# A change to a kernel

A Trainium2 kernel in Tile for eight cores. Each change is traced through the code before it is run; then its result is given, and at the end why.

## The inputs

From the reference program:

~~~python
kernel_name = 'mk_cond_seq_d1_seqx_r2_1c16f7'
~~~

The reference program's inputs, by name, type and shape, before any split over the cores:

~~~text
x: bfloat16 [16, 512, 512]
condB_gatescore: bfloat16 [16]
L0_cond_Wq: bfloat16 [512, 512]
L0_cond_bq: bfloat16 [512]
L0_cond_Wk: bfloat16 [512, 512]
L0_cond_bk: bfloat16 [512]
L0_cond_Wv: bfloat16 [512, 512]
L0_cond_bv: bfloat16 [512]
L0_cond_Wo: bfloat16 [512, 512]
L0_cond_bo: bfloat16 [512]
L0_cond_W1: bfloat16 [512, 2048]
L0_cond_b1: bfloat16 [2048]
L0_cond_W2: bfloat16 [2048, 512]
L0_cond_b2: bfloat16 [512]
L0_cond_gamma1: bfloat16 [512]
L0_cond_beta1: bfloat16 [512]
L0_cond_gamma2: bfloat16 [512]
L0_cond_beta2: bfloat16 [512]
~~~

## The kernel

This version passes the check below.

~~~python
from concourse import mybir
import concourse.bass as bass
import concourse.tile as tile
from concourse.masks import make_identity
from concourse.libnrt import PhysicalAddress, get_dma_mask_from_physical, logical_to_physical_core_id
BF = mybir.dt.bfloat16
F32 = mybir.dt.float32
I32 = mybir.dt.int32
ALU = mybir.AluOpType
ACT = mybir.ActivationFunctionType
AX = mybir.AxisListType
P = 128
T = 512
C = 512
H = 16
DH = 32
FF = 2048
NB = 2
NT = 4
KC = 4
KF = 16
EPS = 1e-5
SCALE = 1.0 / (32.0 ** 0.5)
BOUND = 60.0
SPLIT = 6
TINY = 2.0 ** -64
OFF = (0, 512, 896, 1152)
WID = (512, 384, 256, 128)
def input_shard_spec():
    ax = ("core_a", "core_b", "hbm")
    return {"x": (ax, None, None), "condB_gatescore": (ax,)}
def kernel(tc, ins, outs):
    nc = tc.nc
    W = {k[len("L0_cond_"):]: v for k, v in ins.items() if k.startswith("L0_cond_")}
    x_in, g_in = ins["x"], ins["condB_gatescore"]
    out = outs[0]
    with (
        tc.sbuf_pool(name="const", bufs=1) as cp,
        tc.sbuf_pool(name="wts", bufs=1) as wp,
        tc.sbuf_pool(name="act", bufs=1) as ap_,
        tc.sbuf_pool(name="work", bufs=2) as wk,
        tc.sbuf_pool(name="small", bufs=4) as sm,
        tc.psum_pool(name="ps_m", bufs=3) as ps_m,
        tc.psum_pool(name="ps_c", bufs=1) as ps_c,
    ):
        at_cm = tc.sbuf_pool(name="attn", bufs=1)
        at = at_cm.__enter__()
        ps_s_cm = tc.psum_pool(name="ps_s", bufs=2)
        ps_s = ps_s_cm.__enter__()
        order = tc.manual_schedule(engines={mybir.EngineType.PE, mybir.EngineType.Pool,
                                         mybir.EngineType.DVE, mybir.EngineType.Activation})
        order.__enter__()
        xs = [[ap_.tile([P, C], BF, name=f"x{b}{i}") for i in range(NT)] for b in range(NB)]
        for i in range(NT):
            nc.sync.dma_start(out=xs[0][i][:], in_=x_in[0, i * P:(i + 1) * P, :])
        rows = {}
        def load_vecs(names, eng):
            n = sum(c for _, c in names)
            vec = cp.tile([n, P], BF, name=f"vec{names[0][0]}")
            colv = cp.tile([P, n], F32, name=f"col{names[0][0]}")
            r0 = 0
            for nme, c in names:
                eng.dma_start(out=vec[r0:r0 + c, :], in_=W[nme].rearrange("(r p) -> r p", p=P))
                rows[nme] = (colv, r0)
                r0 += c
            def to_cols():
                pt = ps_m.tile([P, 512], BF, name="pm")
                nc.tensor.transpose(pt[:, 0:n], vec[:], ident[0:n, 0:n])
                nc.vector.tensor_copy(colv[:], pt[:, 0:n])
            return to_cols
        epsc = cp.tile([P, 1], F32, name="epsc")
        nc.vector.memset(epsc[:], EPS)
        dm = cp.tile([P, 1], F32, name="dm")
        nc.scalar.activation(dm[:], epsc[:], ACT.Sqrt)
        cols1 = load_vecs((("gamma1", 4), ("beta1", 4)), nc.gpsimd)
        gate = cp.tile([P, NB], BF, name="gate")
        nc.gpsimd.dma_start(out=gate[:], in_=g_in[:].partition_broadcast(P))
        def load_w(nme, kc, n, eng):
            t = (at if nme in ("Wq", "Wk", "Wv") else wp).tile([P, kc, n], BF, name=f"w_{nme}")
            eng.dma_start(out=t[:], in_=W[nme].rearrange("(k p) n -> p k n", p=P))
            return t
        bvb = cp.tile([P, C], BF, name="bvb")
        Wv = load_w("Wv", KC, C, nc.sync)
        nc.sync.dma_start(out=bvb[:], in_=W["bv"][:].partition_broadcast(P))
        colsq = load_vecs((("bq", 4), ("bk", 4)), nc.sync)
        Wq = load_w("Wq", KC, C, nc.sync)
        Wk = load_w("Wk", KC, C, nc.sync)
        for i in range(NT):
            nc.sync.dma_start(out=xs[1][i][:], in_=x_in[1, i * P:(i + 1) * P, :])
        bob = cp.tile([P, C], BF, name="bob")
        nc.sync.dma_start(out=bob[:], in_=W["bo"][:].partition_broadcast(P))
        b2b = cp.tile([P, C], BF, name="b2b")
        nc.sync.dma_start(out=b2b[:], in_=W["b2"][:].partition_broadcast(P))
        cols2 = load_vecs((("gamma2", 4), ("beta2", 4), ("b1", 16)), nc.sync)
        Wo = load_w("Wo", KC, C, nc.sync)
        W1 = load_w("W1", KC, FF, nc.sync)
        W2 = load_w("W2", KF, C, nc.sync)
        ident = cp.tile([P, P], BF, name="ident")
        make_identity(nc, ident[:])
        nhalf = cp.tile([P, 1], F32, name="nhalf")
        nc.vector.memset(nhalf[:], -0.5)
        sel = cp.tile([P, 4], BF, name="sel")
        nc.vector.memset(sel[:], 0.0)
        for hh in range(4):
            nc.vector.memset(sel[32 * hh:32 * hh + 32, hh:hh + 1], 1.0)
        ones = cp.tile([P, P], BF, name="ones")
        nc.vector.memset(ones[:], 1.0)
        def col(nme, k):
            t, r0 = rows[nme]
            return t[:, r0 + k:r0 + k + 1]
        gf = cp.tile([P, NB], F32, name="gf")
        omg = cp.tile([P, NB], F32, name="omg")
        QT = [at.tile([P, KC, T], BF, name=f"QT{b}") for b in range(NB)]
        KT = [at.tile([P, KC, T], BF, name=f"KT{b}") for b in range(NB)]
        V = [at.tile([P, NT, H, DH + 1], BF, name=f"V{b}") for b in range(NB)]
        ctx = [at.tile([P, NT, H, DH], BF, name=f"ctx{b}") for b in range(NB)]
        for b in range(NB):
            nc.gpsimd.memset(V[b][:, :, :, DH:DH + 1], 1.0)
        def ln_stats(src, on_act=False):
            st = sm.tile([P, 6], F32, name="bn_st")
            nc.vector.bn_stats(st[:], src)
            mv = sm.tile([P, 2], F32, name="bn_mv")
            nc.vector.bn_aggr(mv[:], st[:])
            ve = sm.tile([P, 1], F32, name="bn_ve")
            rs = sm.tile([P, 1], F32, name="bn_rs")
            if on_act:
                nc.scalar.activation(ve[:], mv[:, 1:2], ACT.Sqrt, bias=epsc[:])
            else:
                nc.gpsimd.tensor_scalar(ve[:], mv[:, 1:2], EPS, None, ALU.add)
                nc.gpsimd.tensor_tensor(rs[:], ve[:], nhalf[:], ALU.pow)
            def norm(dst):
                nc.vector.tensor_scalar(dst, src, mv[:, 0:1], rs[:], ALU.subtract, ALU.mult)
            norm.rec = lambda: nc.vector.reciprocal(rs[:], ve[:])
            return norm
        def transpose_chunks(srcs, gname, bname, dst):
            def mk(k):
                def f():
                    p = ps_m.tile([P, 512], BF, name="pm")
                    for i in range(NT):
                        nc.tensor.transpose(p[:, i * P:(i + 1) * P], srcs[i][:, k * P:(k + 1) * P], ident[:])
                    nc.vector.tensor_scalar(dst[:, k, :], p[:], col(gname, k), col(bname, k), ALU.mult, ALU.add)
                return f
            return [mk(k) for k in range(KC)]
        safe = {b: [] for b in range(NB)}
        bad_i = {}
        def qkv_chunks(b):
            st = {}
            st["norms"] = []
            st["xn"] = []
            def ln_st(i):
                st["norms"].append(ln_stats(xs[b][i][:], on_act=(b == 0)))
            def ln_rc(i):
                st["norms"][i].rec()
            def ln_nm(i):
                t = wk.tile([P, C], BF, name="xn", bufs=5)
                st["norms"][i](t[:])
                st["xn"].append(t)
                if b == 1 and i == NT - 1:
                    st["hT"] = wk.tile([P, KC, T], BF, name="hT", bufs=2)
                    st["tr"] = transpose_chunks(st["xn"], "gamma1", "beta1", st["hT"])
            def tr_tile(i, part):
                if part:
                    return tr_evac(i)
                if i == 0:
                    st["hT"] = wk.tile([P, KC, T], BF, name="hT", bufs=2)
                pd = ps_m.tile([P, 512], BF, name="pm")
                pa_ = ps_s.tile([P, 2, 512], F32, name="s")
                pa = pa_[:, 0, 0:256].bitcast(BF)
                src = [pd[:, 0:P], pd[:, P:2 * P], pa[:, 0:P], pa[:, P:2 * P]]
                for k in range(KC):
                    nc.tensor.transpose(src[k], st["xn"][i][:, k * P:(k + 1) * P], ident[:])
                st["trs", i] = src
            def tr_evac(i):
                dst = st["hT"]
                src = st["trs", i]
                for k in range(KC):
                    d = dst[:, k, i * P:(i + 1) * P]
                    if k > 1:
                        nc.scalar.activation(d, src[k], ACT.Identity, bias=col("beta1", k), scale=col("gamma1", k))
                    else:
                        nc.vector.tensor_scalar(d, src[k], col("gamma1", k), col("beta1", k), ALU.mult, ALU.add)
            pend = []
            groups = ((0,), (1, 2, 3)) if b == 0 else ((0, 1), (2, 3))
            nrms = {}
            def sel_mm():
                which, g, sq = pend.pop(0)
                gs = next(x for x in groups if g in x)
                if gs not in nrms:
                    if b == 0:
                        if "nb" not in st:
                            st["nb"] = ps_s.tile([P, 2, 512], F32, name="s")
                        w = NT * 2 * 4 * len(gs)
                        nrms[gs] = st["nb"][:, groups.index(gs), 0:w].rearrange("p (i w h) -> p i w h", i=NT, w=2)
                    else:
                        nrms[gs] = ps_m.tile([P, NT, 2, 4 * len(gs)], F32, name="pm")[:]
                h0 = 4 * gs.index(g)
                for i in range(NT):
                    nc.tensor.matmul(nrms[gs][:, i, which, h0:h0 + 4], lhsT=sq[:, i * P:(i + 1) * P], rhs=sel[:],
                                     start=True, stop=True)
            def qk(which, g):
                Wm, bn, dst = ((Wq, "bq", QT[b]), (Wk, "bk", KT[b]))[which]
                hT = st["hT"]
                p = ps_m.tile([P, 512], F32, name="pm")
                for k in range(KC):
                    nc.tensor.matmul(p[:], lhsT=Wm[:, k, g * P:(g + 1) * P], rhs=hT[:, k, :],
                                     start=(k == 0), stop=(k == KC - 1))
                    yield
                if b == 0:
                    nc.scalar.activation(dst[:, g, :], p[:], ACT.Identity, bias=col(bn, g))
                else:
                    nc.vector.tensor_scalar(dst[:, g, :], p[:], col(bn, g), None, ALU.add)
                sq = at.tile([P, T], BF, name="sq", bufs=5)
                if b == 0 and which:
                    nc.scalar.activation(sq[:], p[:], ACT.Square, bias=col(bn, g))
                else:
                    nc.vector.tensor_tensor(sq[:], dst[:, g, :], dst[:, g, :], ALU.mult)
                if b == 0 and len(pend) == 2:
                    sel_mm()
                pend.append((which, g, sq))
            def check(gs):
                lo = {}
                def check1():
                    while pend and pend[0][1] in gs:
                        sel_mm()
                    nmx = sm.tile([P, 1], F32, name="nmx")
                    nc.vector.tensor_reduce(nmx[:], nrms[gs], AX.XYZ, ALU.max)
                    bad = sm.tile([P, 1], BF, name="nbad")
                    nc.vector.tensor_scalar(bad[:], nmx[:], BOUND / SCALE, None, ALU.is_gt)
                    lo["bad"] = bad
                def check2():
                    if b == 0:
                        pc = ps_c.tile([P, 512], F32, name="c")[:, 0:1]
                    else:
                        pc = ps_m.tile([P, 512], F32, name="pm")[:, 0:1]
                    nc.tensor.matmul(pc, lhsT=ones[:], rhs=lo["bad"][:], start=True, stop=True)
                    ss = cp.tile([P, 1], F32, name=f"safe{b}{gs[0]}")
                    nc.vector.tensor_scalar(ss[:], pc, 0.5, TINY, ALU.is_lt, ALU.max)
                    safe[b].append((gs, ss))
                    kt = KT[b][:, gs[0]:gs[-1] + 1, :]
                    nc.vector.tensor_scalar(kt, kt, ss[:], None, ALU.mult)
                    bi = cp.tile([1, 1], I32 if gs[-1] == 3 else F32, name=f"bad{b}{gs[0]}")
                    if b in bad_i:
                        nc.vector.tensor_scalar(bi[:], pc[0:1], 0.5, bad_i[b][:], ALU.is_gt, ALU.add)
                    else:
                        nc.vector.tensor_scalar(bi[:], pc[0:1], 0.5, None, ALU.is_gt)
                    bad_i[b] = bi
                return [check1, check2]
            def v(i, pool=None):
                hT = st["hT"]
                p = ps_c.tile([P, 512], F32, name="c") if pool else ps_m.tile([P, 512], F32, name="pm")
                for k in range(KC):
                    nc.tensor.matmul(p[:], lhsT=hT[:, k, i * P:(i + 1) * P], rhs=Wv[:, k, :],
                                     start=(k == 0), stop=(k == KC - 1))
                    yield
                nc.vector.tensor_tensor(V[b][:, i, :, 0:DH], p[:].rearrange("p (h d) -> p h d", h=H),
                                        bvb[:].rearrange("p (h d) -> p h d", h=H), ALU.add)
            def each(fn, n=NT):
                return [(lambda i=i: fn(i)) for i in range(n)]
            return dict(vc=lambda i: v(i, 1), st=each(ln_st), rc=each(ln_rc), nm=each(ln_nm), trt=[(lambda p, i=i: tr_tile(i, p)) for i in range(NT)], tr=each(lambda k: st["tr"][k]()), v=each(v),
                        qk=[(lambda w=w, g=g: qk(w, g)) for g in range(4) for w in range(2)],
                        ck=[check(gs) for gs in groups])
        last_exp = [None]
        mask_q = []
        def flush_masks():
            while mask_q:
                mask_q.pop(0)()
        def after(inst, prev, why):
            tc.add_manual_dep(inst.ins, prev.ins.name,
                              mybir.DependencyInfo(mybir.DependencyClass.NoSync, mybir.DependencyReason.SCHED_ONLY),
                              reason=why)
        def attn_ops(b):
            pts = {}
            def score(p_, unit):
                g, pr = divmod(p_, 2)
                if unit[0] == 0:
                    pts[p_] = at.tile([P, 2, 1280], BF, name="pT", bufs=3)
                pt_ = pts[p_]
                s = ps_s.tile([P, 2, 512], F32, name="s")
                o0 = OFF[unit[0]]
                w = sum(WID[j] for j in unit)
                for j in unit:
                    for hh in range(2):
                        q = 32 * (2 * pr + hh)
                        o = OFF[j] - o0
                        nc.tensor.matmul(s[:, hh, o:o + WID[j]],
                                         lhsT=KT[b][q:q + 32, g, j * P:(j + 1) * P],
                                         rhs=QT[b][q:q + 32, g, j * P:T],
                                         start=True, stop=True)
                e = nc.scalar.activation(pt_[:, :, o0:o0 + w], s[:, :, 0:w], ACT.Exp, scale=SCALE)
                last_exp[0] = e
                def masks():
                    for j in unit:
                        blk = pt_[:, :, OFF[j]:OFF[j] + P]
                        nc.gpsimd.affine_select(out=blk, in_=blk, compare_op=ALU.is_ge, fill=0.0, base=0,
                                                pattern=[[0, 2], [1, P]], channel_multiplier=-1)
                mask_q.append(masks)
            def av(p_):
                g, pr = divmod(p_, 2)
                pt_ = pts.pop(p_)
                c = ps_c.tile([P, 512], F32, name="c")[:, 0:264].rearrange("p (a b d) -> p a b d", a=NT, b=2)
                h0 = 4 * g + 2 * pr
                for i in range(NT):
                    for hh in range(2):
                        for j in range(i + 1):
                            o = OFF[j] + (i - j) * P
                            nc.tensor.matmul(c[:, i, hh, :], lhsT=pt_[:, hh, o:o + P], rhs=V[b][:, j, h0 + hh, :],
                                             start=(j == 0), stop=(j == i))
                r = sm.tile([P, NT, 2, 1], F32, name="rl")
                nc.vector.reciprocal(r[:], c[:, :, :, DH:DH + 1])
                nc.vector.tensor_tensor(ctx[b][:, :, h0:h0 + 2, :], c[:, :, :, 0:DH],
                                        r[:].broadcast_to([P, NT, 2, DH]), ALU.mult)
            return score, av
        def exact_block(b, qk, g, hh, i):
            q, kw = 32 * hh, (i + 1) * P
            s = ps_m.tile([P, 512], F32, name="pm")
            nc.tensor.matmul(s[:, 0:kw], lhsT=qk[q:q + 32, 0, i * P:(i + 1) * P], rhs=qk[q:q + 32, 1, 0:kw],
                             start=True, stop=True)
            sb = at.tile([P, 512], F32, name="ex_s", bufs=1)
            nc.vector.tensor_scalar(sb[:, 0:kw], s[:, 0:kw], SCALE, None, ALU.mult)
            nc.gpsimd.affine_select(out=sb[:, i * P:kw], in_=sb[:, i * P:kw], compare_op=ALU.is_ge,
                                    fill=-1.0e38, base=0, pattern=[[-1, P]], channel_multiplier=1)
            m = sm.tile([P, 1], F32, name="ex_m")
            nc.vector.tensor_reduce(m[:], sb[:, 0:kw], AX.X, ALU.max)
            nc.vector.tensor_scalar(sb[:, 0:kw], sb[:, 0:kw], m[:], -1.0e4, ALU.subtract, ALU.max)
            pe = at.tile([P, 512], BF, name="ex_p", bufs=1)
            nc.scalar.activation(pe[:, 0:kw], sb[:, 0:kw], ACT.Exp)
            pt = ps_m.tile([P, 512], BF, name="pm")
            for j in range(i + 1):
                nc.tensor.transpose(pt[:, j * P:(j + 1) * P], pe[:, j * P:(j + 1) * P], ident[:])
            pts = at.tile([P, 512], BF, name="ex_t", bufs=1)
            nc.vector.tensor_copy(pts[:, 0:kw], pt[:, 0:kw])
            c = ps_m.tile([P, 512], F32, name="pm")
            for j in range(i + 1):
                nc.tensor.matmul(c[:, 0:DH + 1], lhsT=pts[:, j * P:(j + 1) * P],
                                 rhs=V[b][:, j, bass.ds(4 * g + hh, 1), :].rearrange("p a d -> p (a d)"),
                                 start=(j == 0), stop=(j == i))
            r = sm.tile([P, 1], F32, name="ex_r")
            nc.vector.reciprocal(r[:], c[:, DH:DH + 1])
            nc.vector.tensor_scalar(ctx[b][:, i, bass.ds(4 * g + hh, 1), :].rearrange("p a d -> p (a d)"),
                                    c[:, 0:DH], r[:], None, ALU.mult)
        def exact_attn(b):
            rv = nc.values_load(bad_i[b][:], min_val=0, max_val=2)
            with tc.If(rv > 0, preferred_fallthrough_block=False):
                inv = sm.tile([P, 4], F32, name="ex_i")
                for gs, ss in safe[b]:
                    for g in gs:
                        nc.vector.reciprocal(inv[:, g:g + 1], ss[:])
                with tc.For_i(0, 4, 1) as g:
                    qk = at.tile([P, 2, T], BF, name="ex_qk", bufs=1)
                    nc.vector.tensor_copy(qk[:, 0:1, :], QT[b][:, bass.ds(g, 1), :])
                    nc.vector.tensor_tensor(qk[:, 1:2, :], KT[b][:, bass.ds(g, 1), :],
                                            inv[:, bass.ds(g, 1)].unsqueeze(2).broadcast_to([P, 1, T]), ALU.mult)
                    for hh in range(4):
                        for i in range(NT):
                            exact_block(b, qk, g, hh, i)
        rr = {}
        h2T = {}
        def oproj_chunks(b):
            st = {"xn": []}
            def init():
                st["cT"] = wk.tile([P, KC, T], BF, name="cT", bufs=1)
            def p_gates():
                nc.gpsimd.tensor_copy(gf[:], gate[:])
                nc.gpsimd.tensor_scalar(omg[:], gf[:], -1.0, 1.0, ALU.mult, ALU.add)
            def p_gb():
                gb = wk.tile([P, C], F32, name="gb", bufs=1)
                nc.gpsimd.tensor_scalar(gb[:], b2b[:], gf[:, b:b + 1], None, ALU.mult)
                st["gb"] = gb
            def p_xb(i):
                xb = wk.tile([P, C], F32, name="xb", bufs=4)
                nc.gpsimd.tensor_tensor(xb[:], xs[b][i][:], bob[:], ALU.add)
                st.setdefault("xb", []).append(xb)
            def p_mul(i):
                r_ = wk.tile([P, C], F32, name="rr", bufs=8)
                nc.gpsimd.tensor_scalar(r_[:], xs[b][i][:], omg[:, b:b + 1], None, ALU.mult)
                rr[b, i] = r_
            def p_add(i):
                nc.gpsimd.tensor_tensor(rr[b, i][:], rr[b, i][:], st["gb"][:], ALU.add)
            def each(fn):
                return [(lambda i=i: fn(i)) for i in range(NT)]
            prep = dict(gates=p_gates, gb=[p_gb], xb=each(p_xb), mul=each(p_mul), add=each(p_add))
            def tr(i):
                p = ps_m.tile([P, 512], BF, name="pm")
                src = ctx[b][:, i].rearrange("p h d -> p (h d)")
                for k in range(KC):
                    nc.tensor.transpose(p[:, k * P:(k + 1) * P], src[:, k * P:(k + 1) * P], ident[:])
                d = st["cT"][:, :, i * P:(i + 1) * P]
                if b == 0 and i % 2:
                    nc.scalar.copy(d, p[:].rearrange("p (k t) -> p k t", k=KC))
                else:
                    nc.vector.tensor_copy(d, p[:].rearrange("p (k t) -> p k t", k=KC))
            def mm(i):
                xb = st["xb"][i]
                p = ps_m.tile([P, 512], F32, name="pm")
                for k in range(KC):
                    nc.tensor.matmul(p[:], lhsT=st["cT"][:, k, i * P:(i + 1) * P], rhs=Wo[:, k, :],
                                     start=(k == 0), stop=(k == KC - 1))
                    yield
                t = wk.tile([P, C], F32, name="x1", bufs=8)
                nc.vector.tensor_tensor(t[:], p[:], xb[:], ALU.add)
                st.setdefault("x1", []).append(t)
                st.setdefault("norms", []).append(ln_stats(t[:]))
                if i > 0:
                    norm(i - 1)
            def norm(i):
                n = wk.tile([P, C], BF, name="xn", bufs=5)
                st["norms"][i](n[:])
                st["xn"].append(n)
            def ln2_end():
                norm(NT - 1)
                h2T[b] = wk.tile([P, KC, T], BF, name="hT", bufs=2)
                st["tr"] = transpose_chunks(st["xn"], "gamma2", "beta2", h2T[b])
            def resid():
                for i in range(NT):
                    nc.vector.scalar_tensor_tensor(rr[b, i][:], st["x1"][i][:], gf[:, b:b + 1], rr[b, i][:],
                                                   ALU.mult, ALU.add)
            trs = [(lambda i=i: tr(i)) for i in range(NT)]
            mms = [(lambda i=i: mm(i)) for i in range(NT)]
            t2 = [(lambda k=k: st["tr"][k]()) for k in range(KC)]
            return init, prep, trs, mms + [ln2_end], t2, resid
        gT = {0: [], 1: []}
        bulks = []
        ps_f = [None]
        def ff1_chunk(b, f, bulk):
            if f % 4 == 0:
                gT[b].append(wk.tile([P, 4, T], BF, name="gT", bufs=6))
            gt = gT[b][f // 4]
            if bulk:
                p = ps_m.tile([P, 512], F32, name="pm")[:]
            else:
                p = ps_f[0].tile([P, 512], F32, name="f")[:]
            for k in range(KC):
                nc.tensor.matmul(p, lhsT=W1[:, k, f * P:(f + 1) * P], rhs=h2T[b][:, k, :],
                                 start=(k == 0), stop=(k == KC - 1))
                yield
            if bulk:
                nc.vector.tensor_scalar(gt[:, f % 4, :], p, col("b1", f), None, ALU.add)
                if f % 4 == 3:
                    bulks.append(gt)
            else:
                e = nc.scalar.activation(gt[:, f % 4, :], p, ACT.Gelu, bias=col("b1", f))
                after(e, last_exp[0], "act table order")
        osb = {}
        def ff2_chunk(b, i):
            o = xs[b][i]
            p = ps_m.tile([P, 512], F32, name="pm")
            for f in range(KF):
                nc.tensor.matmul(p[:], lhsT=gT[b][f // 4][:, f % 4, i * P:(i + 1) * P], rhs=W2[:, f, :],
                                 start=(f == 0), stop=(f == KF - 1))
            nc.vector.scalar_tensor_tensor(o[:], p[:], gf[:, b:b + 1], rr[b, i][:], ALU.mult, ALU.add)
            osb[b, i, 0, C] = o
        def ff2_part(b, i, c0, n):
            o = ap_.tile([P, n], BF, name=f"o{b}{i}{c0}")
            p = ps_m.tile([P, 512], F32, name="pm")
            cs = slice(c0, c0 + n)
            for f in range(KF):
                nc.tensor.matmul(p[:, 0:n], lhsT=gT[b][f // 4][:, f % 4, i * P:(i + 1) * P], rhs=W2[:, f, cs],
                                 start=(f == 0), stop=(f == KF - 1))
            nc.vector.scalar_tensor_tensor(o[:], p[:, 0:n], gf[:, b:b + 1], rr[b, i][:, cs], ALU.mult, ALU.add)
            osb[b, i, c0, n] = o
        def run(fn):
            g_ = fn()
            if g_ is not None:
                for _ in g_:
                    pass
        def stream(fns):
            for fn in fns:
                g_ = fn()
                if g_ is not None:
                    yield from g_
                else:
                    yield
        def pump(st_, n):
            for _ in range(n):
                next(st_, None)
        q0, q1 = qkv_chunks(0), qkv_chunks(1)
        init0, prep0, tr0, mm0, t20, resid0 = oproj_chunks(0)
        init1, prep1, tr1, mm1, t21, resid1 = oproj_chunks(1)
        ops = [attn_ops(b) for b in range(NB)]
        def score(n, unit):
            if n < 16:
                ops[n // 8][0](n % 8, unit)
        def av(n):
            if n >= 0:
                ops[n // 8][1](n % 8)
        def vx(n):
            flush_masks()
            score(n, (2, 3))
            score(n + 1, (0,))
        def vy(n):
            flush_masks()
            score(n + 1, (1,))
            av(n - 1)
        zt = at.tile([P, T], BF, name="sq", bufs=5)
        nc.vector.memset(zt[:], 0.0)
        warm = ps_c.tile([P, 512], F32, name="c")
        def warmup(n):
            for _ in range(n):
                nc.tensor.matmul(warm[:, 0:128], lhsT=zt[:, 0:P],
                                 rhs=zt[:, 0:128], start=True, stop=True)
        warmup(30)
        st_, rc_, nm_, tt_, v_ = q0["st"], q0["rc"], q0["nm"], q0["trt"], q0["v"]
        st_[0]()
        st_[1]()
        rc_[0]()
        nm_[0]()
        rc_[1]()
        st_[2]()
        cols1()
        nm_[1]()
        tt_[0](0)
        tt_[0](1)
        st_[3]()
        rc_[2]()
        nm_[2]()
        tt_[1](0)
        tt_[1](1)
        rc_[3]()
        warmup(6)
        v0 = stream([v_[0]])
        pump(v0, 4)
        nm_[3]()
        tt_[2](0)
        tt_[2](1)
        pump(v0, 1)
        v1_ = stream([lambda: q0["vc"](1)])
        pump(v1_, 4)
        tt_[3](0)
        tt_[3](1)
        pump(v1_, 1)
        run(v_[2])
        colsq()
        prep0["gates"]()
        for f_ in prep0["mul"]:
            f_()
        nc.scalar.activation(dm[:], epsc[:], ACT.Exp)
        ln1 = q1["st"] + q1["nm"]
        xb0 = prep0["xb"]
        cka, ckb = q0["ck"]
        for i, f in enumerate(q0["qk"]):
            run(f)
            if i > 3:
                xb0.pop(0)()
            if i in (3, 5):
                cka[(i - 3) // 2]()
            if i > 1:
                ln1.pop(0)()
        ln1.pop(0)()
        run(v_[3])
        ckb[0]()
        ln1.pop(0)()
        cols2()
        (ckc, ckd), v_ = q1["ck"], q1["v"]
        dense = stream(q1["qk"] + v_)
        pool_work = prep0["gb"] + prep0["add"]
        xb1 = prep1["xb"]
        def bg(lst):
            if lst:
                lst.pop(0)()
        score(0, (0,))
        score(0, (1,))
        for f_ in q1["tr"]:
            f_()
        ckb[1]()
        pump(dense, 3)
        for n in range(7):
            vx(n)
            pump(dense, 3)
            if n == 3:
                ckc[0]()
            vy(n)
            pump(dense, 3 if n == 6 else 2)
            if n == 3:
                ckc[1]()
            bg(pool_work)
        for n in (7, 8):
            vx(n)
            pump(dense, 2)
            if n == 7:
                ckd[0]()
            vy(n)
            pump(dense, 2 if n == 7 else 100)
            if n == 7:
                ckd[1]()
        vx(9)
        exact_attn(0)
        init0()
        tr0[0]()
        tr0[1]()
        vy(9)
        tr0[2]()
        tr0[3]()
        for n in (10, 11):
            vx(n)
            run(mm0[2 * n - 20])
            vy(n)
            run(mm0[2 * n - 19])
        mm0[4]()
        vx(12)
        vy(12)
        bg(xb1)
        NBULK = 8
        f1 = stream(t20 + [(lambda f=f: ff1_chunk(0, f, True)) for f in range(NBULK)])
        vx(13)
        pump(f1, 4)
        vy(13)
        pump(f1, 3)
        bg(xb1)
        for n in (14, 15):
            vx(n)
            pump(f1, 3)
            vy(n)
            pump(f1, 3)
            bg(xb1)
        av(15)
        ps_s_cm.__exit__(None, None, None)
        ps_f_cm = tc.psum_pool(name="ps_f", bufs=4, reuse_waits="tile")
        ps_f[0] = ps_f_cm.__enter__()
        pump(f1, 100)
        for gt in bulks:
            e = nc.scalar.activation(gt[:], gt[:], ACT.Gelu)
            after(e, last_exp[0], "act table order")
        nf = [NBULK]
        def f1_next():
            f = nf[0]
            nf[0] += 1
            run(lambda: ff1_chunk(0, f, False))
        f1_next()
        exact_attn(1)
        init1()
        for i in range(NT):
            tr1[i]()
            if i % 2:
                f1_next()
        while xb1:
            bg(xb1)
        for i in range(NT):
            run(mm1[i])
            f1_next()
        mm1[4]()
        for f_ in prep1["gb"] + [w for pr_ in zip(prep1["mul"], prep1["add"]) for w in pr_]:
            f_()
        while nf[0] < KF:
            f1_next()
        resid0()
        ff2_chunk(0, 0)
        for c_ in t21:
            c_()
        for i in range(1, 4):
            ff2_chunk(0, i)
        resid1()
        for f in range(KF):
            run(lambda f=f: ff1_chunk(1, f, False))
        for i in range(NT - 2):
            ff2_chunk(1, i)
        for i in (NT - 2, NT - 1):
            for c0 in (0, 256):
                ff2_part(1, i, c0, 256)
        order.__exit__(None, None, None)
        ps_f_cm.__exit__(None, None, None)
        at_cm.__exit__(None, None, None)
        ev_cm = tc.sbuf_pool(name="every", bufs=1, reuse_waits="tile")
        evp = ev_cm.__enter__()
        keys = list(osb)
        ALL, NEAR, FAR = range(1, 8), range(1, 4), range(4, 8)
        steps = [(k, rs) for k in keys for rs in ((NEAR, FAR) if k in keys[-SPLIT:] else (ALL,))]
        every = [evp.tile([P, len(rs), k[3]], BF, name="ev%d%d%d%d" % (k[:3] + (rs[0],))) for k, rs in steps]
        outv = out.rearrange("(r b) (i p) c -> b i p r c", b=NB, p=P)
        with tc.collective(replica_groups=[list(range(8))], shared_outs=[e[:] for e in every],
                           sems=len(steps)) as cc:
            for arm in tc.SwitchCoreId([mybir.EngineType.Pool, mybir.EngineType.SP], n=128):
                rank = arm.logical % 8
                base = arm.logical - rank
                tgt = logical_to_physical_core_id(base, arm.node_id_4, trn_type="TRN2")
                if rank == 0:
                    def count(r):
                        src = logical_to_physical_core_id(base + r, arm.node_id_4, trn_type="TRN2")
                        return bin(get_dma_mask_from_physical(src, tgt)).count("1")
                    cc.wait_entry_barrier(synchronizes=[])
                    for n, (k, rs) in enumerate(steps):
                        cs = slice(k[2], k[2] + k[3])
                        lo, hi = rs[0], rs[-1] + 1
                        if lo == 1:
                            nc.sync.dma_start(out=outv[k[0], k[1], :, 0, cs], in_=osb[k][:])
                        cc.wait_inc(cc.sems[n], sum(count(r) for r in rs), acquire=[every[n][:]])
                        nc.sync.dma_start(out=outv[k[0], k[1], :, lo:hi, cs], in_=every[n][:])
                else:
                    pa = PhysicalAddress.from_phys(tgt)
                    mask = get_dma_mask_from_physical(arm.pa.phys, tgt)
                    for n, (k, rs) in enumerate(steps):
                        if rank in rs:
                            cc.remote_dma(every[n][:, rank - rs[0], :], osb[k][:], remote_sem=cc.sems[n], pid=pa.pnc,
                                          routing_id=pa.rid, dma_engine_mask=mask)
        ev_cm.__exit__(None, None, None)
~~~

## The check

Each version is built for the chip and then run in the instruction-level simulator with its race detector on. The run must end, and the outputs must be finite and agree with the reference within bounds. A version can fail by a data race, a semaphore race, a deadlock, NaN or inf, wrong values, a read of memory that it has not written, or a refusal by the build. The simulator fills memory that was never written with NaN and refuses most reads of bytes that still belong to an earlier tile. Tile gives a tile its slot at its first write; tiles of one tag take their slots in the order in which the code first writes them, while other ready work may be reordered; a deadlock over slots is found when the kernel is built.

## Change 1, to the kernel above

~~~diff
--- before.py
+++ after.py
@@ -103,6 +103,9 @@
         nc.vector.memset(sel[:], 0.0)
         for hh in range(4):
             nc.vector.memset(sel[32 * hh:32 * hh + 32, hh:hh + 1], 1.0)
+        e0 = cp.tile([P, P], BF, name="e0")
+        nc.gpsimd.memset(e0[:], 0.0)
+        nc.gpsimd.memset(e0[0:1, :], 1.0)
         ones = cp.tile([P, P], BF, name="ones")
         nc.vector.memset(ones[:], 1.0)
         def col(nme, k):
@@ -126,8 +129,7 @@
             if on_act:
                 nc.scalar.activation(ve[:], mv[:, 1:2], ACT.Sqrt, bias=epsc[:])
             else:
-                nc.gpsimd.tensor_scalar(ve[:], mv[:, 1:2], EPS, None, ALU.add)
-                nc.gpsimd.tensor_tensor(rs[:], ve[:], nhalf[:], ALU.pow)
+                nc.gpsimd.tensor_scalar(rs[:], mv[:, 1:2], EPS, -0.5, ALU.add, ALU.pow)
             def norm(dst):
                 nc.vector.tensor_scalar(dst, src, mv[:, 0:1], rs[:], ALU.subtract, ALU.mult)
             norm.rec = lambda: nc.vector.reciprocal(rs[:], ve[:])
@@ -390,14 +392,19 @@
                 else:
                     nc.vector.tensor_copy(d, p[:].rearrange("p (k t) -> p k t", k=KC))
             def mm(i):
-                xb = st["xb"][i]
                 p = ps_m.tile([P, 512], F32, name="pm")
+                if b == 0:
+                    nc.tensor.matmul(p[:], lhsT=ident[:], rhs=xs[b][i][:], start=True, stop=False)
+                    nc.tensor.matmul(p[:], lhsT=e0[:], rhs=bob[:], start=False, stop=False)
                 for k in range(KC):
                     nc.tensor.matmul(p[:], lhsT=st["cT"][:, k, i * P:(i + 1) * P], rhs=Wo[:, k, :],
-                                     start=(k == 0), stop=(k == KC - 1))
+                                     start=(b == 1 and k == 0), stop=(k == KC - 1))
                     yield
                 t = wk.tile([P, C], F32, name="x1", bufs=8)
-                nc.vector.tensor_tensor(t[:], p[:], xb[:], ALU.add)
+                if b == 0:
+                    nc.scalar.copy(t[:], p[:])
+                else:
+                    nc.vector.tensor_tensor(t[:], p[:], st["xb"][i][:], ALU.add)
                 st.setdefault("x1", []).append(t)
                 st.setdefault("norms", []).append(ln_stats(t[:]))
                 if i > 0:
@@ -535,12 +542,9 @@
             f_()
         nc.scalar.activation(dm[:], epsc[:], ACT.Exp)
         ln1 = q1["st"] + q1["nm"]
-        xb0 = prep0["xb"]
         cka, ckb = q0["ck"]
         for i, f in enumerate(q0["qk"]):
             run(f)
-            if i > 3:
-                xb0.pop(0)()
             if i in (3, 5):
                 cka[(i - 3) // 2]()
             if i > 1:
~~~

### Trace

1. The diff, hunk by hunk.
 - Hunk 1 adds `e0`, a [128,128] BF tile in `cp` (bufs=1, its own tag), with two Pool memsets: all zero, then row 0 to 1.0.
 - Hunk 2, in `ln_stats` with `on_act` false, replaces two Pool ops through `ve` and `nhalf` by one Pool `tensor_scalar` into `rs` with immediates EPS and -0.5, ops add and pow. `ve` is then unwritten on that path, and `nhalf` is unread.
 - Hunk 3, in `mm(i)`: for b == 0 two extra matmuls enter the `pm` accumulation group (`ident` with `xs[0][i]`, `e0` with `bob`), the `Wo` loop no longer starts the group, and evacuation is `nc.scalar.copy` into `x1`. For b == 1 the old add remains.
 - Hunk 4 drops `xb0` and its four calls in the qk loop; tag `xb` (bufs=4) loses four allocations.

2. `e0` contents. `nc.gpsimd.memset(e0[:], 0.0)` covers all 128 partitions and 128 columns; `nc.gpsimd.memset(e0[0:1, :], 1.0)` covers partition 0. Both write SBUF from Pool, which is legal, and the start partition is 0. Does the second write land after the first? Partition 0 belongs to Q7 core 0 in both instructions, and the overlap is a WAW on one tile that Tile tracks. The matmul read in `mm0` is a tracked RAW from Pool to PE. Every byte is written before that read.

3. The value of the `e0` matmul. The Trainium skill's TensorE page gives `lhsT.T @ rhs`. With lhsT = `e0`, out[m, n] = sum over k of e0[k, m] * bob[k, n] = bob[0, n] for every m. `bob` is filled by `partition_broadcast(P)`, so row 0 holds `bo`. The result is `bo` on all 128 rows, the same bf16 value that the old `xb` added. Shapes are K=128, M=128, N=512, and one bank is 512 fp32, so the output fits exactly.

4. The value of the `ident` matmul. `ident` is BF [128,128] and `xs[0][i]` is BF [128,512]; ident.T @ x = x, exact in fp32. Both operands are BF, so dtypes agree. Is `xs[0][i]` still the input at this time? `ff2_chunk` takes `o = xs[b][i]` and overwrites it, but `ff2_chunk(0, 0)` is written after `mm0`. PE order is manual, and the DVE overwrite depends on the earlier PE read as WAR. The input is intact.

5. Accumulation flags. For b == 0: ident has start=True, stop=False; e0 has start=False, stop=False; k=0 has start=(b == 1 and k == 0) = False; k=3 has stop=True. So there is one first matmul and five accumulates. For b == 1: k=0 start = True, k=3 stop. Each group owns its `pm` tile, which takes a whole bank. Is another start issued inside the same bank? No: the tile is alone in its bank, and `run(mm0[...])` drains the generator in one go. The has_written rule is kept.

6. The generator still yields four times per `mm`; the two added matmuls go before the first yield. `mm0` is called through `run`, so yield counts do not alter any pump. The ordering of PE stays as written.

7. The evacuation. `nc.scalar.copy(t[:], p[:])` reads PSUM F32 [128,512] and writes SBUF F32. ScalarE may read PSUM. `t` is `x1`, bufs=8; four from b=0 and four from b=1, no reuse. `ln_stats(t[:])` on DVE then reads `t` through a tracked ACT to DVE edge. Could ACT's manual order form a cycle? ACT order is the code's: within n=10, `vx(10)` issues exps for scores 10 and 11, then `mm0[0]`'s copy, then `vy(10)`'s exp. The copy waits on PE's `mm` matmuls, which come after the scores of `vx` in PE order and before those of `vy`. Those matmuls need `cT` (copies issued before) and a `pm` slot.

8. The `pm` slot, three buffers. `mm0[0]`'s predecessors in the tag are the `tr0` tiles, released by copies on ACT or DVE that were issued earlier. `tr0[1]` and `tr0[3]` use ACT, earlier in ACT order than the `mm0` copy. No waiter precedes its release. `vy(10)`'s score needs an `s` slot released by an exp earlier in ACT order. The cycle question closes: every wait points backwards in issue order.

9. Engines with `rs`. Before, `rs` was written by Pool `tensor_tensor`; now `nc.gpsimd.tensor_scalar(rs[:], mv[:, 1:2], EPS, -0.5, ALU.add, ALU.pow)` gives (var + EPS)^(-0.5), the same reciprocal deviation. Operands are F32 [128,1] in SBUF with two immediates. The old code ran Pool `tensor_scalar` with two ops (`omg`: mult, add) and Pool pow in `tensor_tensor`, so both the two-op form and the pow ALU operation are used by printed Pool code; their combination asks for no further operand kind. Is the base positive? Variance is non-negative and EPS is 1e-5, so no NaN arises.

10. `ve` on the off path: `ve = sm.tile(...)` is still created but never written. A tile gets its slot at first write, so an unwritten tile claims none. Does anything read it? `norm.rec` reads `ve`, but it is called only through `rc_` of q0, where on_act is True. `q1["rc"]` is built but never called, and `mm` never calls `rec`. For q0, `ve` is written by ACT and `rs` by DVE reciprocal, unchanged.
 The `nhalf` tile is written and unread, which is harmless.

11. Removed `xb0` calls. `prep0["xb"]` filled `st["xb"]` of chunk set 0; the only reader was `mm`, and for b == 0 that branch no longer touches it. For b == 1, `st["xb"][i]` is filled by the four `bg(xb1)` calls: after n=12, 13, 14 and 15, with `while xb1` before `mm1`. All four precede `mm1[0]`. Tag `xb` now holds four tiles in four slots, with no reuse. `pool_work` is unaffected.

12. `bob` still has its DMA on the sync queue; its first reader moves from Pool to PE in `mm0`, and Pool reads follow for b=1. Tracked RAW covers each. `cp` grows by 128 × 2 = 256 bytes per partition, small.

13. Values and table order. The sum in `p` is Wo product + x + bo in fp32, equal to the old result up to rounding order. The ScalarE copy among exps needs no other function set, since the skill's ScalarE page has copy in every set. `last_exp` edges are NoSync and still target a Gelu after exps.

14. Forecast. No fault is found. The riskiest new access is the b == 0 accumulation group in `mm`, closed by `start=(b == 1 and k == 0)` with `start=True` on the `ident` matmul. The second risk is the fused add and pow on Pool; all its operands are legal as printed. A pass is expected.

Verdict before the run: it passes the check (chance of passing: 85 in 100).

### Result

The version was refused by the build.

~~~text
AssertionError: tensor_scalar on nc.gpsimd: op0=add and op1=pow must each be one of bypass, add, subtract, mult, max, min, is_equal, is_gt, is_ge, is_le, is_lt, the Pool engine's TENSOR_SCALAR op set (neuron-cc: NCC_IXCG966 "Instruction engine check failed (Pool)"; a bit-vector op pair is a Vector-engine-only form there, NCC_IBIR766). not_equal and the bit-vector ops run on nc.vector.tensor_scalar; divide, pow, mod and abs_max on neither engine's tensor_scalar
~~~

## Trying a fix

The build refuses `nc.gpsimd.tensor_scalar(rs[:], mv[:, 1:2], EPS, -0.5, ALU.add, ALU.pow)`: op0=add is in the Pool set that the message lists, op1=pow is not, and the message bars pow from tensor_scalar on the Vector engine too. Change 1 wrote this line in `ln_stats`. Step 9 inferred its legality from the two-op form of `omg` and the pow in a Pool `tensor_tensor`, but legality belongs to the instruction and operation together. A repair has to add EPS and raise to -0.5 without pow in a tensor_scalar. Moving the line to `nc.vector` would be refused as well. The add through `ve`, then the `tensor_tensor` pow against `nhalf`, passed before the change. No other printed tensor_scalar uses pow. The accumulation of x and `bo` on the TensorEngine stays.

~~~diff
--- before.py
+++ after.py
@@ -130,5 +130,6 @@
                 nc.scalar.activation(ve[:], mv[:, 1:2], ACT.Sqrt, bias=epsc[:])
             else:
-                nc.gpsimd.tensor_scalar(rs[:], mv[:, 1:2], EPS, -0.5, ALU.add, ALU.pow)
+                nc.gpsimd.tensor_scalar(ve[:], mv[:, 1:2], EPS, None, ALU.add)
+                nc.gpsimd.tensor_tensor(rs[:], ve[:], nhalf[:], ALU.pow)
             def norm(dst):
                 nc.vector.tensor_scalar(dst, src, mv[:, 0:1], rs[:], ALU.subtract, ALU.mult)
~~~

The patched pair is the form that the passing kernel used, so the refusal should go, and `ve` and `nhalf` have a writer and a reader again. No tile is added. The refusal came early and may have hidden a fault in the rest of the change: six matmuls in one `pm` group, the ScalarE evacuation, or the 256 bytes per partition of `e0`. The group has one start and one stop, and the waits point backwards, so a pass is likely. Chance of passing: 90 in 100.

The patched version passed the check.

The run confirms that the restored pair builds and that the version passes the whole check, with `e0`, the six-matmul group and the ScalarE copy in place; it was not run on a chip. The patch cures the fault for the check and adds no order beyond that of the passing kernel. It gives up hunk 2, the fusion of two Pool ops into one. Since it restores the two lines of the passing kernel, the patched version is that kernel with hunks 1, 3 and 4, and the run tested those three together.

## Why change 1 failed

The operation set belongs to the instruction form on its engine, so a pow accepted in a Pool `tensor_tensor` says nothing of a Pool `tensor_scalar`. The rule comes from the build message. Before the change these lines were protected because the Pool `tensor_scalar` in `ln_stats` did only the addition, and the power took its exponent from the tile `nhalf`.

On a chip. The build refuses this version, so no program exists and nothing reaches a chip.

The trace in hindsight. Step 9 went wrong. It argued that "both the two-op form and the pow ALU operation are used by printed Pool code" and that "their combination asks for no further operand kind". The first statement is true, but it does not show that the combination is allowed: the only pow in the kernel before the change is in a `tensor_tensor`, and its Pool `tensor_scalar` lines use add or mult only. The second speaks of operands, while the build also checks the operation. A whole tile, `nhalf`, was filled with -0.5 to feed that `tensor_tensor` although an immediate would have been simpler, which was a hint that the immediate form might be unavailable.

Step 14 named this line only as the second risk and closed it with the words "all its operands are legal as printed", which tests operands and not the operation. The risk that it ranked first, the `b == 0` accumulation group, stands unchanged in the patched version, which passed.

To carry over. When a change fuses a `tensor_tensor` into a `tensor_scalar` with immediates, check each ALU op against the set for that instruction form on that engine; the same op in another form on the engine does not show it is allowed.
